# A change to a kernel

A Trainium2 kernel in raw Bass. Each change is traced through the code before it is run; then its result is given, and at the end why.

## The inputs

From the reference program:

~~~python
kernel_name = 'mk_adaln_d1_jaxref_r4_9c84b6'
~~~

The reference program's inputs, by name, type and shape:

~~~text
L0_attn_X: float32 [4, 512, 512]
L0_attn_W_in: float32 [1536, 512]
L0_attn_b_in: float32 [1536]
L0_attn_W_out: float32 [512, 512]
L0_attn_b_out: float32 [512]
L0_ffn_gate_w: float32 [64, 512]
L0_ffn_gu_w: float32 [64, 256, 512]
L0_ffn_dp_w: float32 [64, 512, 128]
L0_ffn_sh_gate_w: float32 [128, 512]
L0_ffn_sh_up_w: float32 [128, 512]
L0_ffn_sh_down_w: float32 [512, 128]
L0_ffn_sh_gate1_w: float32 [1, 512]
L0_c: float32 [4, 512]
L0_wmod: float32 [512, 3072]
~~~

## The kernel

This version passes the check below. Parts that the changes do not touch are left out, as marked.

~~~python
from contextlib import ExitStack
import numpy as np
import concourse.bass as bass
from concourse import mybir
ALU = mybir.AluOpType
ACT = mybir.ActivationFunctionType
F32 = mybir.dt.float32
BF16 = mybir.dt.bfloat16
I32 = mybir.dt.int32
U32 = mybir.dt.uint32
P = 128
BATCH = 4
SEQ = 512
D = 512
KC = D // P
TPB = SEQ // P
TOKENS = BATCH * SEQ
TILES = TOKENS // P
ROT = D // 2
HALF = ROT // 2
EXPERTS = 64
TOPK = 8
INNER = 128
EV = EXPERTS + 1
GU = 2 * INNER
WROW = KC * GU + D
WSLOTS = 4
SLOT_COLS = TOKENS // P
PAIRS = TOKENS * TOPK
XW = D + EXPERTS
EXPERT_TILES = TOKENS * TOPK // P + EXPERTS
PLAN = EXPERT_TILES + 8
ROUND = 8
AHEAD = 7
YBUFS = 4
# ... lines 36 to 47 stand in the diff
ROOT_GUESS = 1.8348545e-20
C_ID, C_TRI, C_TRI65, C_FLAT = 0, 128, 256, 256 + EV
CONSTS = C_FLAT + PLAN
# ... lines 51 to 56 stand in the diff
    def mark(self, ins):
        ins.then_inc(self.sem, 1)
        self.n += 1
        return self.start + self.n
def build(nc, x_in, w_in, b_col, b_row, w_out, b_out, gates, experts, c_t, w_mod, tables, rope_rows,
          rope_cols, out):
    slots = nc.dram_tensor("slot_table", [P * EXPERTS * SLOT_COLS, 1], I32)
    h2_rows = nc.dram_tensor("h2_rows", [TOKENS, XW], F32)
    y_rows = nc.dram_tensor("y_rows", [PAIRS, D], F32)
    h2t_kept = nc.dram_tensor("h2t_kept", [P, KC * SEQ], F32)
    mod_rows = nc.dram_tensor("mod_rows", [BATCH, NMOD * D], F32)
    ctx = ExitStack()
    with ctx:
        def sb(name, shape, dt=F32):
            return ctx.enter_context(nc.sbuf_tensor(name, shape, dt))
        def sem(name):
            return ctx.enter_context(nc.semaphore(name))
        x = sb("x", [P, TILES * D])
        front = sb("front", [P, KC * NMOD * D])
        region = [front[:, i * KC * D:(i + 1) * KC * D] for i in range(NMOD)]
# ... lines 77 to 87 left out
        wqkv = sb("wqkv", [P, KC * 3 * D])
        win = wqkv[:, :].rearrange("p (k e) -> p k e", k=KC)
# ... lines 90 to 105 left out
        ident = const[:, C_ID:C_ID + P]
# ... lines 107 to 111 left out
        pair = sb("pair", [P, TILES, TOPK], I32)
        first_row = sb("first_row", [P, EXPERTS], I32)
# ... lines 114 to 119 left out
        mean_var = sb("mean_var", [P, TILES, 2])
        rstd = sb("rstd", [P, TILES])
        shift = sb("shift", [P, TILES])
        std = sb("std", [P, TILES])
# ... lines 124 to 135 left out
        replaced = sb("replaced", [P, TPB, EXPERTS])
        mask = sb("mask", [P, TPB, EV], BF16)
        seen = sb("seen", [P, TPB + 1, EV], BF16)
        etop = sb("etop", [P, TPB, EXPERTS])
        wtok = sb("wtok", [P, TPB, EXPERTS])
# ... lines 141 to 144 left out
        gate_sh = sb("gate_sh", [P, TILES])
        rank_i = sb("rank_i", [P, TPB, EXPERTS], I32)
        rank_c = sb("rank_c", [P, TPB, EXPERTS], I32)
        key = sb("key", [P, TPB, EXPERTS])
        ktop = sb("ktop", [P, TILES, TOPK])
        spot = sb("spot", [P, TPB, TOPK], I32)
        spot_p = sb("spot_p", [P, TPB, TOPK], I32)
        spot_c = sb("spot_c", [P, TPB, TOPK], I32)
        place = [sb(f"place{i}", [P, TPB, TOPK], I32) for i in range(2)]
        arow = region[5][:, 0:D]
        count_f = sb("count_f", [EV, 1])
        count_i = sb("count_i", [EV, 1], I32)
        tiles_i = sb("tiles_i", [EV, 1], I32)
        tiles_f = sb("tiles_f", [EV, 1])
        col_step = sb("col_step", [EV, 1])
        cum = sb("cum", [EV, 1])
        past = sb("past", [EV, PLAN])
        plan_f = sb("plan_f", [1, 2, PLAN])
        plan = sb("plan", [1, 2, PLAN], I32)
        cum_i = sb("cum_i", [1, EV], I32)
        rounds_f = sb("rounds_f", [1, 1])
        rounds_i = sb("rounds_i", [1, 1], I32)
        xg = [front[:, i * XW:(i + 1) * XW] for i in range(ROUND)]
        gid = sb("gid", [P, ROUND], I32)
        sid = sb("sid", [P, ROUND], I32)
        wgt = sb("wgt", [P, ROUND])
# ... lines 171 to 181 stand in the diff
                 + [qcos[:, :], qsin[:, :], shared_act[:, :], shared_inter[:, :]]
                 + [shared_w[:, i * D:(i + 1) * D] for i in range(3)] + [region[5][:, i * D:(i + 1) * D] for i in (2, 3)])
        early = [early[k * TILES:(k + 1) * TILES] for k in range(EARLY)]
        assert all(len(e) == TILES for e in early)
        modr = [h2[0:BATCH, 0:3, :], h2T[0:BATCH, 0:3, :]]
        bout_r = h2[0:BATCH, 3, :]
# ... lines 188 to 194 stand in the diff
        s_cT = sem("s_cT")
        s_small = sem("s_small")
        s_wmod_part = [sem(f"s_wmod0_{k}") for k in range(KC)]
        s_wmod = [sem(f"s_wmod{i}") for i in range(NMOD)]
        s_x0 = sem("s_x0")
        s_x1 = sem("s_x1")
        s_xrest = sem("s_xrest")
        s_win = [sem("s_win_q"), sem("s_win_k"), sem("s_win_v")]
        s_att = sem("s_att")
        s_late = sem("s_late")
        s_modw = sem("s_modw")
        s_rows_a = sem("s_rows_a")
        s_rows_b = sem("s_rows_b")
        s_rows_g = sem("s_rows_g")
        s_prefill = sem("s_prefill")
        s_h2w = sem("s_h2w")
        s_kept = sem("s_kept")
        s_again = sem("s_again")
        s_scat = [sem("s_scat0"), sem("s_scat1")]
# ... lines 214 to 277 left out
        s_place = sem("s_place")
        s_cnt = sem("s_cnt")
        s_ntile = sem("s_ntile")
        s_cum = sem("s_cum")
        s_past = sem("s_past")
        s_flat = sem("s_flat")
        s_plan = sem("s_plan")
        s_w = sem("s_w")
        s_xg = [sem(f"s_xg{i}") for i in range(ROUND)]
        s_gid = sem("s_gid")
        s_sid = sem("s_sid")
        s_wgt = sem("s_wgt")
        s_T = sem("s_T")
        s_xT = sem("s_xT")
        s_G = sem("s_G")
        s_sl = sem("s_sl")
        s_in = sem("s_in")
        s_I = sem("s_I")
        s_iT = sem("s_iT")
# ... lines 297 to 305 stand in the diff
        s_pre = sem("s_pre")
        s_pool_sum = sem("s_pool_sum")
        s_row3 = sem("s_row3")
        s_out = sem("s_out")
        x_view = x_in.rearrange("(b i p) d -> b p i d", i=TPB, p=P)
        out_view = out.rearrange("(g p) d -> p g d", p=P)
        x_tiles = x[:, :].rearrange("p (g d) -> p g d", g=TILES)
        h2_view = h2_rows[:, 0:D].rearrange("(b i p) d -> b p i d", i=TPB, p=P)
        w_view = h2_rows[:, D:XW].rearrange("(b i p) e -> b p i e", i=TPB, p=P)
        y_view = y_rows[:, :].rearrange("(g p k) d -> g p k d", p=P, k=TOPK)
        def x_at(g):
            return x[:, bass.ds(g * D, D)]
        def mod_row(m, b):
            return mod_rows[b, m * D:(m + 1) * D].unsqueeze(0).to_broadcast([P, D])
        def apart(eng):
            eng.nop(nofuse=True)
        FIRST_TURN = (3, 5, 6, 7)
        LAST = BATCH - 1
        KEPT, HELD = 1, 2
# ... lines 325 to 329 left out
        HT = TPB // 2
        def finish_h2(eng, b, tiles=range(TPB)):
            eng.wait_ge(s_rows_b, 32 * (b + 1))
            eng.wait_ge(s_tpC, KC * (b + 1))
            for i in tiles:
                eng.tensor_tensor(h2[:, i, :], h2[:, i, :], rows_b[:, 0, :], ALU.mult).then_inc(s_h2m, 1)
                eng.wait_ge(s_h2m, TPB * b + i + 1)
                eng.tensor_tensor(h2[:, i, :], h2[:, i, :], rows_b[:, 1, :], ALU.add).then_inc(s_h2, 1)
        def rounds_used(eng):
            return eng.value_load(rounds_i[0:1, 0:1], min_val=0, max_val=ROUNDS - 1) + 1
        block = ctx.enter_context(nc.Block())
        @block.sync
        def _(sp):
# ... lines 343 to 345 left out
            sp.dma_start(x_tiles[:, 0:TPB, :], x_view[0]).then_inc(s_x0, 16)
# ... lines 347 to 369 left out
            def store_rows(half):
                sp.wait_ge(s_modr, half + 1)
                sp.dma_start(mod_rows[:, :].rearrange("b (m d) -> b m d", m=NMOD)[:, 3 * half:3 * half + 3, :],
                             modr[half]).then_inc(s_modw, 16)
                sp.wait_ge(s_modw, 16 * (half + 1))
            store_rows(0)
            load_rows_a(0)
            sp.dma_start(x_tiles[:, TPB:2 * TPB, :], x_view[1]).then_inc(s_x1, 16)
            for m in range(3, NMOD):
                load_wmod(m)
            for b in range(2, BATCH):
                sp.dma_start(x_tiles[:, b * TPB:(b + 1) * TPB, :], x_view[b]).then_inc(s_xrest, 16)
# ... lines 382 to 387 left out
            sp.dma_start(slots[:, :].rearrange("(p c) w -> p (c w)", p=P), tbl[:, 0:EXPERTS * SLOT_COLS]).then_inc(s_prefill, 16)
# ... lines 389 to 409 left out
            def load_w(e):
                slot = (e & (WSLOTS - 1)) * WROW
                sp.dma_start(wqkv[:, bass.ds(slot, WROW)], experts[bass.ds(e, 1)].rearrange("o p w -> (o p) w")).then_inc(s_w, 16)
# ... lines 413 to 431 left out
            picks_in(2)
            load_table(2)
            picks_in(3)
            for i in range(3, len(PARTS)):
                load_table(i)
            sp.wait_ge(s_plan, 2)
            def next_w(e):
                done = sp.value_load(cum_i[0:1, bass.ds(e - WSLOTS, 1)], min_val=1, max_val=EXPERT_TILES)
                sp.wait_ge(s_d, done)
                apart(sp)
                sp.wait_ge(s_w, 16 * e - 16)
                apart(sp)
                load_w(e)
            def all_landed(e):
                tiles = sp.value_load(cum_i[0:1, e:e + 1], min_val=e, max_val=EXPERT_TILES)
                for j, landed in enumerate(s_sc):
                    sp.wait_ge(landed, ((tiles + (YBUFS - 1 - j)) >> (YBUFS.bit_length() - 1)) * 16)
                    apart(sp)
            def read_early(k, groups):
# ... lines 451 to 458 stand in the diff
                next_w(e)
# ... lines 460 to 495 stand in the diff
            pool.iota(tbl[:, :], pattern=[[0, DUMMY_COL + 1]], base=PAIRS, channel_multiplier=0).then_inc(s_fill, 1)
            pool.iota(pair[:, :, :], pattern=[[P * TOPK, TILES], [1, TOPK]], base=0, channel_multiplier=TOPK).then_inc(s_fill, 1)
            pool.iota(first_row[:, :], pattern=[[TOKENS, EXPERTS]], base=0, channel_multiplier=0).then_inc(s_fill, 1)
            def put_pair(b, i, k, done):
                pool.indirect_dma_start(
                    out=slots[:, :], out_offset=bass.IndirectOffsetOnAxis(ap=place[b % 2][:, i, k:k + 1], axis=0),
                    in_=pair[:, b * TPB + i, k:k + 1], in_offset=None).then_inc(done, 16)
            def scatter(b, first, last):
                pool.wait_ge(s_place, b + 1)
                for n in range(first, last):
                    put_pair(b, n // TOPK, n % TOPK, s_scat[b % 2])
            def scatter_picks(i, tiles):
                for k in PICKS[i]:
                    for n in tiles:
                        put_pair(LAST, n, k, s_scat_last[i])
            def landed(b, n):
                pool.wait_ge(s_scat[b % 2], 16 * (TOPK * TPB * (b // 2) + n))
            pool.wait_ge(s_rows_a, 48)
            for i in range(TPB):
# ... lines 515 to 518 left out
                pool.tensor_tensor(x_at(i), x_at(i), rows_a[:, 2, :], ALU.add).then_inc(s_first_res, 1)
                pool.wait_ge(s_first_res, 2 * i + 2)
                pool.tensor_tensor(x_at(i), x_at(i), res_t, ALU.add).then_inc(s_res, 1)
# ... lines 522 to 532 left out
            def gather(t, s):
                if not (isinstance(t, int) and t < ROUND):
                    pool.wait_ge(s_T, t - ROUND + 1)
                    pool.wait_ge(s_wgt, t - ROUND + 1)
                apart(pool)
                pool.indirect_dma_start(
                    out=xg[s], out_offset=None, in_=h2_rows[:, :],
                    in_offset=bass.IndirectOffsetOnAxis(ap=gid[:, s:s + 1], axis=0),
                    bounds_check=TOKENS - 1, oob_is_err=False).then_inc(s_xg[s], 16)
            def put_rows(t, s):
                pool.wait_ge(s_sid, t + 1)
                pool.wait_ge(s_y, t + 1)
                apart(pool)
# ... lines 546 to 558 left out
            first_gathers(range(0, 3))
            pool.wait_ge(s_scat_last[0], 16 * TPB * len(PICKS[0]))
            scatter_picks(2, range(TPB))
            first_gathers(range(3, 5))
            pool.wait_ge(s_scat_last[1], 16 * TPB * len(PICKS[1]))
            scatter_picks(3, range(TPB))
            first_gathers(range(5, AHEAD))
            def round_pool(r):
                for s in range(ROUND):
                    for n in ([AHEAD, AHEAD + 1] if s == 0 else [s + AHEAD + 1] if s + 1 < ROUND else []):
                        pool.wait_ge(s_gid, r * ROUND + n + 1)
                        gather(r * ROUND + n, n % ROUND)
                    put_rows(r * ROUND + s, s)
            round_pool(0)
            used = rounds_used(pool)
            with pool.Fori(1, ROUNDS) as r:
                with pool.If(r < used):
                    round_pool(r)
            for n in range(AHEAD):
# ... lines 578 to 584 stand in the diff
            sc.wait_ge(s_cT, 16)
            sc.activation(silu_c[:, :], cT[:, :], ACT.Silu).then_inc(s_silu, 1)
            def norm1(b):
                sc.wait_ge(s_mv, b + 1)
                if b:
                    sc.wait_ge(s_tpA, KC * b)
                    sc.wait_ge(s_res, TPB * b)
                for i in range(TPB):
                    sc.activation(xn[:, i, :], x_at(b * TPB + i), ACT.Identity, bias=shift[:, b * TPB + i:b * TPB + i + 1],
                                  scale=rstd[:, b * TPB + i:b * TPB + i + 1]).then_inc(s_xn, 1)
            def turned_h(b, part=range(KC)):
                sc.wait_ge(s_modv, 1)
                if b:
                    sc.wait_ge(s_q, KC * b)
                for c in part:
                    sc.wait_ge(s_tpA, KC * b + c + 1)
                    at = c * BATCH + b
                    sc.activation(hT[:, c, :], bank[c % 2 if b else FIRST_TURN[c]][:, :], ACT.Identity, bias=firstc[:, at:at + 1],
                                  scale=firstc[:, KC * BATCH + at:KC * BATCH + at + 1]).then_inc(s_hT, 1)
# ... lines 604 to 613 left out
            def take_q(b, part=range(KC)):
# ... lines 615 to 618 left out
                for c in part:
# ... lines 620 to 629 left out
            def turned_h2(b, part=range(KC)):
# ... lines 631 to 636 left out
                for c in part:
# ... lines 638 to 706 left out
            def take_x(t, s):
                sc.wait_ge(s_T, t + 1)
# ... lines 709 to 716 left out
            def own_pairs(t, r, s):
                col = sc.value_load(plan[0:1, 0, bass.ds(t, 1)], min_val=0, max_val=DUMMY_COL)
# ... lines 719 to 721 left out
                e = ((col >> (SLOT_COLS.bit_length() - 1)) + (EXPERTS - 1)) & (EXPERTS - 1)
                sc.activation(wgt[:, s:s + 1], xg[s][:, bass.ds(e + D, 1)], ACT.Copy).then_inc(s_wgt, 1)
                sc.activation(sid[:, s:s + 1], tbl[:, bass.ds(col, 1)], ACT.Copy).then_inc(s_sid, 1)
            def round_act(r):
                for s in range(ROUND):
                    take_x(r * ROUND + s + 2, s + 2)
                    if not isinstance(r, int):
                        pass
                    elif s + 1 < ROUND:
                        sc.wait_ge(s_tbl[PART_OF_TILE[s]], 16)
                    else:
                        for i in range(3, len(PARTS)):
                            sc.wait_ge(s_tbl[i], 16)
                    own_pairs(r * ROUND + s, r, s)
                    silu(r * ROUND + s, s)
            take_x(0, 0)
            take_x(1, 1)
            sc.wait_ge(s_plan, 2)
            round_act(0)
            used = rounds_used(sc)
# ... lines 742 to 747 stand in the diff
                ve.wait_ge(t.sem, t.mark(ins))
            t0 = Tally(s_v)
            ve.memset(ones_bf[:, :], 1.0).then_inc(s_cst, 1)
            ve.memset(ones1[:, :], 1.0).then_inc(s_cst, 1)
            step(t0, ve.memset(heads[:, :], 0.0))
            for i in range(TPB):
                ve.memset(heads[i * QUAD:i * QUAD + 1, :], 1.0).then_inc(s_cst, 1)
            ve.memset(mask[:, :, 0:1], 1.0).then_inc(s_cst, 1)
            ve.memset(seen[:, TPB, :], 0.0).then_inc(s_cst, 1)
            def one_over_root(t, n, to, last, cols=slice(0, TPB)):
                step(t, ve.tensor_scalar(to.bitcast(I32), var[:, n, cols].bitcast(I32), 1, 0x7fffffff,
                                         ALU.logical_shift_right, ALU.bitwise_xor))
                step(t, ve.tensor_scalar(to, to, ROOT_GUESS, None, ALU.mult))
                for i in range(3):
                    step(t, ve.scalar_tensor_tensor(out=corr[:, n, cols], in0=to, scalar=-0.5, in1=to, op0=ALU.mult, op1=ALU.mult))
                    step(t, ve.tensor_tensor(corr[:, n, cols], corr[:, n, cols], var[:, n, cols], ALU.mult))
                    done = ve.scalar_tensor_tensor(out=to, in0=corr[:, n, cols], scalar=1.5, in1=to, op0=ALU.add, op1=ALU.mult)
                    if last is None or i < 2:
                        step(t, done)
                    else:
                        done.then_inc(last, 1)
# ... lines 769 to 773 left out
            def stats1(b, t=None, tiles=range(TPB)):
# ... lines 775 to 778 left out
                for i in range(TPB):
                    ve.wait_ge(s_vl, a - TPB + 1 + i)
                    apart(ve)
                    c = t.mark(ve.bn_aggr(mean_var[:, b * TPB + i, :], stats[:, i, :]))
                ve.wait_ge(s_vl, c)
                step(t, ve.tensor_scalar(var[:, 0, :], mean_var[:, at, 1], LN_EPS, None, ALU.add))
# ... lines 785 to 788 left out
            def residual(b, tiles=range(TPB)):
                for i in tiles:
# ... lines 791 to 795 left out
                    ve.scalar_tensor_tensor(out=res_t, in0=rows_a[:, 1, :], scalar=std[:, g:g + 1], in1=xn[:, i, :],
                                            op0=ALU.add, op1=ALU.mult).then_inc(s_pres, 1)
                    ve.wait_ge(s_pres, g - TPB + 1)
                    ve.scalar_tensor_tensor(out=x_at(g), in0=res_t, scalar=mean_var[:, g, 0:1], in1=rows_a[:, 2, :],
                                            op0=ALU.add, op1=ALU.add).then_inc(s_res, 1)
# ... lines 801 to 805 left out
            t0.mark(ve.tensor_copy(first[0], mod_bank[0]))
            step(t0, ve.tensor_scalar(first[1], mod_bank[1], 1.0, None, ALU.add))
# ... lines 808 to 810 left out
            def away_from_zero(m, to):
# ... lines 812 to 819 left out
                step(t0, ve.tensor_scalar(mod_t[2], mod_t[0], -1.0, None, ALU.add))
# ... lines 821 to 823 left out
            step(t0, ve.tensor_tensor(mod_t[0], bout_r, first[0], ALU.add))
            t0.mark(ve.tensor_tensor(modr[0][:, 1, :], modr[0][:, 0, :], first[1], ALU.mult))
# ... lines 826 to 829 left out
            def keys_values(b, tiles=range(TPB), between=None):
                for i in tiles:
# ... lines 832 to 836 left out
                    t.mark(ve.tensor_tensor(kb, bank[2][:, :], bias_kv[:, 0, :], ALU.add))
# ... lines 838 to 843 left out
                    step(t, ve.tensor_tensor(kb[:, 0:ROT], kb[:, 0:ROT], rope_t[:, 0:ROT], ALU.add))
# ... lines 845 to 848 left out
                    step(t, ve.tensor_tensor(vb, bank[3][:, :], bias_kv[:, 1, :], ALU.add))
# ... lines 850 to 853 left out
            def key_roots(b):
# ... lines 855 to 861 left out
                assert t.n == VA - 6 * TPB, t.n
            def rope_queries(b):
# ... lines 864 to 874 left out
                ve.tensor_tensor(qT[:, 1, :], qT[:, 1, :], rope_q[1], ALU.add).then_inc(s_qro, 1)
                assert t.n == VQ - 1, t.n
# ... lines 877 to 894 left out
            def spots(b, at, t):
                step(t, ve.tensor_scalar(spot[:, at, :], ktop[:, b * TPB:(b + 1) * TPB, :][:, at, :], -1.0, None, ALU.add))
# ... lines 897 to 899 left out
            def places(b):
# ... lines 901 to 906 left out
                step(t, ve.tensor_tensor(rank_c[:, :, :], rank_i[:, :, :],
                                         first_row[:, :].unsqueeze(1).to_broadcast([P, TPB, EXPERTS]), ALU.bitwise_or))
                ve.scalar_tensor_tensor(out=key[:, :, :], in0=rank_c[:, :, :], scalar=1.0, in1=mask[:, :, 1:EV],
                                        op0=ALU.add, op1=ALU.mult).then_inc(s_key, 1)
# ... lines 911 to 917 left out
                assert t.n == VD, t.n
            def weights(b):
# ... lines 920 to 926 left out
                step(t, ve.tensor_scalar(sh1[:, :], esh[:, :], 1.0, None, ALU.add))
                ve.reciprocal(gate_sh[:, b * TPB:(b + 1) * TPB], sh1[:, :]).then_inc(s_gate, 1)
                step(t, ve.reciprocal(rsum[:, :], esum[:, :]))
                ve.tensor_tensor(wtok[:, :, :], wtok[:, :, :], rsum[:, :].unsqueeze(2).to_broadcast([P, TPB, EXPERTS]),
                                 ALU.mult).then_inc(s_wt, 1)
            VB = 3 * TPB + 12
            def add_x(b, i, t=None):
# ... lines 934 to 940 left out
                step(t, ve.tensor_tensor(g, bank[4 + i % 2][:, :], g, ALU.add))
                ve.nop().then_inc(s_or, 1)
                step(t, ve.bn_stats(stats2[:, i, :], g))
                apart(ve)
                step(t, ve.bn_aggr(mean_var2[:, i, :], stats2[:, i, :]))
            def roots2(b):
                t = Tally(s_vb, VB * b + 3 * TPB)
                step(t, ve.tensor_scalar(var[:, 1, :], mean_var2[:, :, 1], LN_EPS, None, ALU.add))
# ... lines 949 to 951 left out
                assert t.n == VB - 3 * TPB
            def roots2_half(b, j, t):
                at = slice(HT * j, HT * j + HT)
                step(t, ve.tensor_scalar(var[:, 1, at], mean_var2[:, at, 1], LN_EPS, None, ALU.add))
# ... lines 956 to 958 left out
            def choose_half(b, j, t):
# ... lines 960 to 975 left out
                for i in range(TPB)[at]:
                    step(t, ve.tensor_tensor(seen[:, i + 1, :], seen[:, i, :], mask[:, i, :], ALU.add))
# ... lines 978 to 980 left out
            def places_half(b, j, t):
# ... lines 982 to 989 left out
                step(t, ve.tensor_tensor(rank_c[:, at, :], rank_i[:, at, :],
                                         first_row[:, :].unsqueeze(1).to_broadcast([P, HT, EXPERTS]), ALU.bitwise_or))
                ve.scalar_tensor_tensor(out=key[:, at, :], in0=rank_c[:, at, :], scalar=1.0, in1=mask[:, at, 1:EV],
                                        op0=ALU.add, op1=ALU.mult).then_inc(s_key, 1)
# ... lines 994 to 999 left out
            def choose(b):
# ... lines 1001 to 1008 left out
                apart(ve)
# ... lines 1010 to 1017 left out
                for i in range(TPB):
                    step(t, ve.tensor_tensor(seen[:, i + 1, :], seen[:, i, :], mask[:, i, :], ALU.add))
                    ve.nop().then_inc(s_mask, 1)
                assert t.n == VC, t.n
# ... lines 1022 to 1030 left out
            def shared_sum(b, tiles=range(TPB)):
                for i in tiles:
                    g = b * TPB + i
                    ve.wait_ge(s_shd, g + 1)
                    ve.scalar_tensor_tensor(out=x_at(g), in0=bank[down_banks[b][i]][:, :], scalar=gate_sh[:, g:g + 1],
                                            in1=x_at(g), op0=ALU.mult, op1=ALU.add).then_inc(s_sht, 1)
            def tokens(t, n):
                col = ve.value_load(plan[0:1, 0, bass.ds(t, 1)], min_val=0, max_val=DUMMY_COL)
                if not (isinstance(t, int) and t < ROUND):
                    ve.wait_ge(s_T, t - ROUND + 1)
# ... lines 1041 to 1056 left out
            t0.mark(ve.tensor_scalar(modr[1][:, 0, :], mod_bank[4], 1.0, None, ALU.add))
# ... lines 1058 to 1067 left out
            for b in range(BATCH):
# ... lines 1069 to 1094 left out
                else:
# ... lines 1096 to 1112 left out
                    step(t0, ve.tensor_scalar(count_f[:, :], count_i[:, :], float(P - 1), None, ALU.add))
# ... lines 1114 to 1118 left out
                    step(t0, ve.tensor_scalar(col_step[:, :], tiles_f[:, :], -1.0, float(SLOT_COLS), ALU.mult, ALU.add))
# ... lines 1120 to 1122 left out
                    t0.mark(ve.tensor_copy(cum_i[:, :], bank[6][0:1, 8:8 + EV]))
                    step(t0, ve.tensor_scalar(rounds_f[:, :], bank[6][0:1, 8 + EV - 1:8 + EV], -1.0, None, ALU.add))
# ... lines 1125 to 1129 left out
                    t0.mark(ve.tensor_tensor(plan_f[:, 0, :], bank[7][0:1, 0:PLAN], const[0:1, C_FLAT:C_FLAT + PLAN], ALU.add))
# ... lines 1131 to 1142 left out
                    ve.wait_ge(s_sht, TILES)
            def gated(t, s):
                ve.wait_ge(s_wgt, t + 1)
# ... lines 1146 to 1151 left out
            def take_y(t, r, s):
                ve.wait_ge(s_d, t + 1)
                if not (isinstance(t, int) and t < YBUFS):
                    ve.wait_ge(s_sc[s % YBUFS], 16 * (ROUND // YBUFS) * r + 16 * (s // YBUFS))
                ve.tensor_copy(yb[s % YBUFS], bank[4 + s % 2][:, :]).then_inc(s_y, 1)
            def take_inter(t, s):
                ve.wait_ge(s_I, t + 1)
                if not (isinstance(t, int) and t < 2):
                    ve.wait_ge(s_d, t - 1)
                ve.tensor_copy(iT[s % 2], bank[6 + s % 2][:, 0:P]).then_inc(s_iT, 1)
            LISTS = [(), (5,), (6,), (7, 8), (9, 10), (11, 12), (13,), (14,)]
            def first_lists(s):
                for n in LISTS[s]:
                    if n < AHEAD:
                        first_tokens([n])
                    else:
                        if n == AHEAD:
                            for i in range(3, len(PARTS)):
                                ve.wait_ge(s_tbl[i], 16)
                        tokens(n, n % ROUND)
            def round_ve(r):
                for s in range(ROUND):
                    t = r * ROUND + s
                    if isinstance(r, int):
                        first_lists(s)
                    else:
                        tokens(t + AHEAD, (s + AHEAD) % ROUND)
                    if not (isinstance(t, int) and t < 1):
                        take_inter(t - 1, (s - 1) % 2)
                    gated(t, s)
                    if not (isinstance(t, int) and t < 2):
                        take_y(t - 2, r if s >= 2 else r - 1, (s - 2) % ROUND)
            round_ve(0)
            used = rounds_used(ve)
            with ve.Fori(1, ROUNDS) as r:
                with ve.If(r < used):
                    round_ve(r)
            take_inter(used * ROUND - 1, ROUND - 1)
# ... lines 1190 to 1221 stand in the diff
            def modulate(m, chunks=range(KC)):
                for k in chunks:
                    if m == 0:
                        pe.wait_ge(s_wmod_part[k], 16)
                    elif k == 0:
                        pe.wait_ge(s_wmod[m], 16)
                    mm = pe.matmul(mod_bank[m], silu_c[:, k * BATCH:(k + 1) * BATCH], wmod[m][:, k, :],
                                   start=(k == 0), stop=(k == KC - 1), tile_position=(0, QUAD if m == 1 else 0))
                if k == KC - 1:
                    mm.then_inc(s_mod, 1)
            def modulate_side_by_side(ms):
                for m in ms:
                    pe.wait_ge(s_wmod[m], 16)
                for k in range(KC):
                    for m in ms:
                        q = (NMOD - 1 - m) * QUAD
                        mm = pe.matmul(mod_bank[m], silu_c[:, k * BATCH:(k + 1) * BATCH], wmod[m][:, k, :],
                                       start=(k == 0), stop=(k == KC - 1), tile_position=(0, q))
                        if k == KC - 1:
                            mm.then_inc(s_mod_late, 1)
# ... lines 1242 to 1247 left out
            for c in range(KC):
                for i in range(TPB):
                    if c == 0:
                        pe.wait_ge(s_xn, i + 1)
                    mm = pe.transpose(bank[FIRST_TURN[c]][:, i * P:(i + 1) * P], xn[:, i, c * P:(c + 1) * P], ident)
                mm.then_inc(s_tpA, 1)
            pe.wait_ge(s_first, 1)
            for m in range(2):
                for c in range(KC):
                    at = (m * KC + c) * BATCH
                    mm = pe.transpose(bank[2][:, at:at + BATCH], first[m][:, c * P:(c + 1) * P], ident[0:BATCH, 0:BATCH])
            mm.then_inc(s_modT, 1)
            modulate(2, range(2, KC))
            def turn_h(b, part=range(KC)):
                for c in part:
# ... lines 1263 to 1268 left out
                    for i in range(TPB):
                        if c == 0:
                            pe.wait_ge(s_xn, TPB * b + i + 1)
                        mm = pe.transpose(bank[c % 2][:, i * P:(i + 1) * P], xn[:, i, c * P:(c + 1) * P], ident)
                    mm.then_inc(s_tpA, 1)
            def keys_values(b, *groups):
# ... lines 1275 to 1278 left out
                for i, j in groups or [(i, j) for i in range(TPB) for j in range(2)]:
                    if i or b:
                        pe.wait_ge(s_kvr, 2 * TPB * b + 2 * (i - 1) + j + 1)
                    for k in range(KC):
                        if b == 0 and i == 0:
                            pe.wait_ge(s_hT, k + 1)
                        mm = pe.matmul(bank[2 + j][:, :], hT[:, k, i * P:(i + 1) * P],
                                       win[:, k, (j + 1) * D:(j + 2) * D], start=(k == 0), stop=(k == KC - 1))
                    mm.then_inc(s_kv, 1)
            def queries(b, part=range(KC)):
                for c in part:
# ... lines 1290 to 1293 left out
                    for k in range(KC):
                        mm = pe.matmul(bank[4 + c % 2][:, :], win[:, k, c * P:(c + 1) * P], hT[:, k, :],
                                       start=(k == 0), stop=(k == KC - 1))
                    mm.then_inc(s_q, 1)
            def sum_keys(b):
# ... lines 1299 to 1302 left out
                for i in range(TPB):
                    at = slice(i * QUAD, (i + 1) * QUAD)
                    mm = pe.matmul(bank[7][at, :], krn[:, i:i + 1].to_broadcast([P, QUAD]), kv[:, i, :], start=True, stop=True,
                                   tile_position=(0, i * QUAD))
                    mm.then_inc(s_ar, 1)
            def turn_sums(b):
# ... lines 1309 to 1314 left out
                for c in range(KC):
                    mm = pe.matmul(bank[6][:, c:c + 1], arow[:, c * P:(c + 1) * P], heads[:, :], start=True, stop=True)
                mm.then_inc(s_as, 1)
            def project(b, i):
# ... lines 1319 to 1324 left out
                for k in range(KC):
                    mm = pe.matmul(bank[4 + i % 2][:, :], qT[:, k, i * P:(i + 1) * P], woa[:, k, :],
                                   start=(k == 0), stop=(k == KC - 1))
                mm.then_inc(s_o, 1)
            def turn_h2(b, part=range(KC)):
# ... lines 1330 to 1333 left out
                for c in part:
                    if c >= 2:
                        pe.wait_ge(s_h2T, KC * b + c - 1)
                    for i in range(TPB):
                        mm = pe.transpose(bank[c % 2][:, i * P:(i + 1) * P], h2[:, i, c * P:(c + 1) * P], ident)
                    mm.then_inc(s_tpC, 1)
            def score(b):
# ... lines 1341 to 1344 left out
                for i in range(TPB):
                    for k in range(KC):
                        mm = pe.matmul(bank[7][:, i * EV:(i + 1) * EV], h2T[:, k, i * P:(i + 1) * P], gate_w[:, k, :],
                                       start=(k == 0), stop=(k == KC - 1))
                    mm.then_inc(s_g, 1)
            def turn_h2_half(b, j):
# ... lines 1351 to 1353 left out
                for c in range(KC):
                    for i in range(HT):
                        o = HT * P * (c % 2) + i * P
                        mm = pe.transpose(bank[c // 2][:, o:o + P], h2[:, HT * j + i, c * P:(c + 1) * P], ident)
                    if c % 2:
                        mm.then_inc(s_tpC, 1)
            def score_half(b, j):
# ... lines 1361 to 1363 left out
                for i in range(HT * j, HT * j + HT):
                    for k in range(KC):
                        mm = pe.matmul(bank[7][:, i * EV:(i + 1) * EV], xn[:, k, i * P:(i + 1) * P], gate_w[:, k, :],
                                       start=(k == 0), stop=(k == KC - 1))
                    mm.then_inc(s_g, 1)
            def shared_gate_up(b, halves=range(2)):
# ... lines 1370 to 1379 left out
                for j in halves:
                    for k in range(KC):
                        at = k * GU + j * INNER
                        mm = pe.matmul(bank[gate_banks[b] + j][:, :], shared_w[:, at:at + INNER], h2T_of[b][:, k, :],
                                       start=(k == 0), stop=(k == KC - 1))
                if j == 1:
                    mm.then_inc(s_shg, 1)
# ... lines 1387 to 1424 left out
            for m in range(2):
                for c in range(KC):
                    at = (m * KC + c) * BATCH
                    mm = pe.transpose(bank[0][:, at:at + BATCH], modr[1][:, m, c * P:(c + 1) * P], ident[0:BATCH, 0:BATCH])
            mm.then_inc(s_modT, 1)
# ... lines 1430 to 1482 left out
            def turn(t, r, s):
                pe.wait_ge(s_xg[s], 16 * (r + 1))
                if not (isinstance(t, int) and t < 2):
                    pe.wait_ge(s_xT, t - 1)
                for k in range(KC):
                    mm = pe.transpose(bank[s % 2][:, k * P:(k + 1) * P], xg[s][:, k * P:(k + 1) * P], ident)
                mm.then_inc(s_T, 1)
            def gate_up(t, s, w):
                for k in range(KC):
                    mm = pe.matmul(bank[2 + s % 2][:, 0:GU], xT[s % 4][:, k, :], wqkv[:, bass.ds(w + k * GU, GU)],
                                   start=(k == 0), stop=(k == KC - 1))
                mm.then_inc(s_G, 1)
            def down(t, s, w):
                pe.wait_ge(s_iT, t + 1)
                if not (isinstance(t, int) and t < 2):
                    pe.wait_ge(s_y, t - 1)
                pe.matmul(bank[4 + s % 2][:, :], iT[s % 2], wqkv[:, bass.ds(w + KC * GU, D)],
                          start=True, stop=True).then_inc(s_d, 1)
            def turn_inter(t, s):
# ... lines 1502 to 1504 left out
                pe.transpose(bank[6 + s % 2][:, 0:P], inter[s % 2], ident).then_inc(s_I, 1)
            kept = [pe.alloc_register(n) for n in ("pe_last_but_one_at", "pe_last_at", "pe_next_at", "pe_next_loads")]
            def expert_of(t):
                e = pe.value_load(plan[0:1, 1, bass.ds(t, 1)], min_val=1, max_val=EXPERTS)
                return (e & (WSLOTS - 1)) * WROW, e * 16
            def round_pe(r):
                again = not isinstance(r, int)
                w, loaded = {}, {}
                if again:
                    for i in range(3):
                        w[i - 2] = pe.snap(kept[i], min_val=0, max_val=(WSLOTS - 1) * WROW)
                    loaded[0] = pe.snap(kept[3], min_val=16, max_val=16 * EXPERTS)
                else:
                    w[0], loaded[0] = expert_of(r * ROUND)
                for s in range(ROUND):
# ... lines 1520 to 1526 left out
                    w[s + 1], loaded[s + 1] = expert_of(t + 1)
                    if not again and s == 1:
                        pe.wait_ge(s_sht, TILES)
                    if again or t >= 1:
                        turn_inter(t - 1, (s - 1) % 2)
                    if again or t >= 2:
                        down(t - 2, (s - 2) % 2, w[s - 2])
                for i in range(3):
                    pe.reg_mov(kept[i], w[ROUND - 2 + i])
                pe.reg_mov(kept[3], loaded[ROUND])
            pe.wait_ge(s_plan, 2)
            pe.wait_ge(s_shi, BATCH)
            turn(0, 0, 0)
            turn(1, 0, 1)
            round_pe(0)
            used = rounds_used(pe)
            with pe.Fori(1, ROUNDS) as r:
                with pe.If(r < used):
                    round_pe(r)
            end = used * ROUND
# ... lines 1547 to 1566 stand in the diff
    c[:, C_TRI:C_TRI + P] = np.triu(np.ones((P, P)), 1)
    c[:EV, C_TRI65:C_TRI65 + EV] = np.triu(np.ones((EV, EV)))
    c[:, C_FLAT:C_FLAT + PLAN] = np.arange(PLAN)
    inv = (1.0 / np.float32(10000.0) ** (np.arange(0, ROT, 2, dtype=np.float32) / np.float32(ROT))).astype(np.float32)
    freqs = np.arange(SEQ, dtype=np.float32)[:, None] * inv[None, :]
    cos = np.cos(freqs.astype(np.float64)).astype(np.float32)
    sin = np.sin(freqs.astype(np.float64)).astype(np.float32)
    by_row = lambda a: np.ascontiguousarray(a.reshape(TPB, P, ROT).transpose(1, 0, 2))
    rows = np.stack([by_row(np.concatenate([cos, cos], 1)), by_row(np.concatenate([-sin, sin], 1))])
    cols = np.ascontiguousarray(np.stack([cos.T, sin.T]))
    return c, rows, cols
def _layout(i):
    g = {n: np.asarray(a) for n, a in i.items()}
    order = np.concatenate([np.arange(0, ROT, 2), np.arange(1, ROT, 2), np.arange(ROT, D)])
    qkv = np.concatenate([order, D + order, 2 * D + order])
    chunks = lambda a: np.ascontiguousarray(a.reshape(KC, P, -1).transpose(1, 0, 2))
    w_in = chunks(g["L0_attn_W_in"][qkv].T)
    b_in = g["L0_attn_b_in"][qkv]
    w_out = chunks(g["L0_attn_W_out"].T[order])
    gates = chunks(np.concatenate([g["L0_ffn_sh_gate1_w"], g["L0_ffn_gate_w"]]).T)
# ... lines 1587 to 1599 left out
def kernel(**inputs):
# ... lines 1601 to 1604 left out
    for name, a in _layout(inputs).items():
        arrays[f"in_{name}"] = a
        args.append(nc.dram_tensor(f"in_{name}", a.shape, mybir.dt.from_np(a.dtype), kind="ExternalInput").ap())
# ... lines 1608 to 1611 left out
~~~

## The check

Each version is built for the chip and then run in the instruction-level simulator with its race detector on. The run must end, and the outputs must be finite and agree with the reference within bounds. A version can fail by a data race, a semaphore race, a deadlock, NaN or inf, wrong values, a read of memory that it has not written, or a refusal by the build. The simulator fills memory that was never written with NaN and refuses most reads of bytes that still belong to an earlier tile. The race detector takes semaphore waits and drains, with what follows from them, as order. Queue order serves between TensorE's matmuls and transposes, except in the row-tile case below; on another engine it does not order a compute instruction's write after an earlier compute instruction's read, whatever the distance. It also counts as data races, when nothing orders them, two engines on one PSUM bank and 32-partition quadrant, reads included; two matmuls from different row tiles of one tiling mode into one bank and quadrant; and two Pool instructions in which different Q7 cores both read or both write the same 16 partitions, the cores being counted from each operand's start partition. A wait on an engine's compute instruction covers its earlier compute instructions. Most reads of SBUF or PSUM bytes last written under another tensor's name are refused, padding included.

## Change 1, to the kernel above

~~~diff
--- before.py
+++ after.py
@@ -36,12 +36,12 @@
 ROUNDS = EXPERT_TILES // ROUND
 assert AHEAD <= ROUND == PLAN - EXPERT_TILES
 DUMMY_COL = EV * SLOT_COLS
-BACK = 5
-SOON = 2
-FIRST_SUMS = 2 * BACK
+HALVES = 10
+AHEAD_HALVES = HALVES - 1
+FIRST_ROWS = 8
 EARLY = 2
 LATE = TOPK - EARLY
-BY_PE = 4
+HALF_ROWS = LATE // 2
 NMOD = 6
 LN_EPS = 1e-5
 NEG = -3.0e38
@@ -51,6 +51,14 @@
 PICKS = [(7, 6, 5), (4, 3), (2, 1), (0,)]
 PARTS = [(1, 4), (4, 6), (6, 8), (8, 27), (27, 46), (46, EXPERTS + 1)]
 PART_OF_TILE = [0, 0, 0, 1, 1, 2, 2, 5]
+LOWER, UPPER = 1, 0
+READS = [(LOWER, g) for g in range(AHEAD_HALVES)] + [(UPPER, 0)]
+for g in range(1, TILES):
+    READS.append((UPPER, g))
+    if AHEAD_HALVES + g - 1 < TILES:
+        READS.append((LOWER, AHEAD_HALVES + g - 1))
+READ_AT = {half: n for n, half in enumerate(READS)}
+assert len(READ_AT) == 2 * TILES
 class Tally:
     def __init__(self, sem, start=0):
         self.sem, self.start, self.n = sem, start, 0
@@ -171,11 +179,9 @@
         xT = [h2T[:, i, :].rearrange("p (k t) -> p k t", k=KC) for i in range(4)]
         act, inter, iT = ([region[5][:, (2 * j + i) * P:(2 * j + i + 1) * P] for i in range(2)] for j in range(3))
         yb = [region[4][:, i * D:(i + 1) * D] for i in range(YBUFS)]
-        back_at = [((0, 1, 2), (9, 10, 11)), ((3, 4, 5), (12, 13, 14)), ((6, 7, 8), (23, 24, 25)),
-                   ((16, 17, 18), (26, 27, 28)), ((20, 21, 22), (29, 30, 31))]
-        back_half = [[(wqkv if h[0] >= 20 else front)[:, (h[0] % 20) * D:(h[0] % 20 + LATE // 2) * D]
-                      .rearrange("p (k d) -> p k d", k=LATE // 2) for h in halves] for halves in back_at]
-        back = [[half[:, k, :] for half in halves for k in range(LATE // 2)] for halves in back_half]
+        half_at = [9, 12, 23, 26, 29, 3, 0, 6, 20, 16]
+        half_rows = [(wqkv if a >= 20 else front)[:, (a % 20) * D:(a % 20 + HALF_ROWS) * D].rearrange("p (k d) -> p k d", k=HALF_ROWS)
+                     for a in half_at]
         early = ([wo[:, i, :] for i in range(4)] + [xn[:, i, :] for i in range(4)] + [h2[:, i, :] for i in range(4)]
                  + [rows_a[:, i, :] for i in range(3)] + [rows_b[:, i, :] for i in range(2)] + [bias_kv[:, i, :] for i in range(2)]
                  + [r[:, 2 * i:2 * i + 2, :].rearrange("p a c -> p (a c)") for r in (kcos, ksin) for i in range(2)]
@@ -188,7 +194,7 @@
         first = [h2T[0:BATCH, 3, :], shared_inter[0:BATCH, :]]
         mod_t = [shared_w[0:BATCH, i * D:(i + 1) * D] for i in range(3)]
         bank = [ctx.enter_context(nc.psum_tensor(f"bank{i}", [P, 512], F32)) for i in range(8)]
-        sum_bank = [bank[i] for i in (0, 1, 2, 3, 6)]
+        sum_bank = [bank[i] for i in (0, 1, 2, 3, 6, 7, 4, 5)]
         QUAD = P // TPB
         mod_bank = [bank[0][0:BATCH, :], bank[1][QUAD:QUAD + BATCH, :], bank[4][0:BATCH, :]] + [bank[6][q * QUAD:q * QUAD + BATCH, :] for q in (2, 1, 0)]
         s_const = sem("s_const")
@@ -297,9 +303,9 @@
         s_d = sem("s_d")
         s_y = sem("s_y")
         s_sc = [sem(f"s_sc{i}") for i in range(YBUFS)]
-        s_fl = [[sem(f"s_fl{i}a"), sem(f"s_fl{i}b")] for i in range(BACK)]
+        s_half = [sem(f"s_half{i}") for i in range(HALVES)]
         s_early = [sem(f"s_early{k}") for k in range(EARLY)]
-        s_esum = sem("s_esum")
+        s_taken = sem("s_taken")
         s_ft = sem("s_ft")
         s_fm = sem("s_fm")
         s_fo = sem("s_fo")
@@ -451,8 +457,19 @@
                 all_landed(EXPERTS - (TOPK - 1 - k))
                 for g in groups:
                     sp.dma_start(early[k][g], y_view[g, :, TOPK - 1 - k, :]).then_inc(s_early[k], 16)
-            def read_back(g, h):
-                sp.dma_start(back_half[g % BACK][h], y_view[g, :, h * LATE // 2:(h + 1) * LATE // 2, :]).then_inc(s_fl[g % BACK][h], 16)
+            def read_half(n):
+                h, g = READS[n]
+                sp.dma_start(half_rows[n % HALVES], y_view[g, :, h * HALF_ROWS:(h + 1) * HALF_ROWS, :]).then_inc(s_half[n % HALVES], 16)
+            def through_down(e):
+                done = sp.value_load(cum_i[0:1, e:e + 1], min_val=1, max_val=EXPERT_TILES)
+                sp.wait_ge(s_d, done)
+                apart(sp)
+            def through_gathered(used, first, last):
+                sp.wait_ge(s_wgt, used * ROUND + last + 1 - ROUND)
+                apart(sp)
+                for s in range(first, min(last + 1, AHEAD)):
+                    sp.wait_ge(s_xg[s], used * 16 + 16)
+                    apart(sp)
             with sp.Fori(WSLOTS + 1, EXPERTS - 3) as e:
                 next_w(e)
             for e in range(EXPERTS - 3, EV):
@@ -460,36 +477,37 @@
                 n = e - (EXPERTS - 3)
                 read_early(n // 2, range(TILES // 2 * (n % 2), TILES // 2 * (n % 2 + 1)))
             all_landed(EXPERTS - LATE // 2)
-            for g in range(3):
-                read_back(g, 1)
-            for g in range(3, BACK):
-                done = sp.value_load(cum_i[0:1, EXPERTS - BACK + g:EXPERTS - BACK + g + 1], min_val=1, max_val=EXPERT_TILES)
-                sp.wait_ge(s_d, done)
-                apart(sp)
-                read_back(g, 1)
-            def refill_second(g):
-                sp.wait_ge(s_row3, g - BACK + 1)
-                sp.wait_ge(s_pre, g - BACK + 1)
-                read_back(g, 1)
+            for n in range(3):
+                read_half(n)
+            used = rounds_used(sp)
+            through_down(EXPERTS - 2)
+            read_half(3)
+            through_down(EXPERTS - 1)
+            read_half(4)
+            through_gathered(used, 2, 5)
+            read_half(5)
+            sp.wait_ge(s_T, used * ROUND + 2)
+            apart(sp)
+            through_gathered(used, 0, 2)
+            read_half(6)
+            through_gathered(used, 5, 7)
+            read_half(7)
+            sp.wait_ge(s_d, used * ROUND)
+            apart(sp)
             sp.wait_ge(s_w, 16 * EXPERTS)
-            for g in range(BACK, BACK + SOON):
-                refill_second(g)
-            used = rounds_used(sp)
+            read_half(8)
             for landed in s_sc:
                 sp.wait_ge(landed, used * (16 * ROUND // YBUFS))
             apart(sp)
-            for g in range(BACK):
-                read_back(g, 0)
-                if 1 <= g <= BACK - SOON:
-                    refill_second(BACK + SOON + g - 1)
-            for g in range(TILES):
-                if g + BACK < TILES:
+            read_half(9)
+            for n in range(HALVES, len(READS)):
+                h, g = READS[n - HALVES]
+                if h == LOWER:
+                    sp.wait_ge(s_row3, g + 1)
+                    sp.wait_ge(s_pre, g + 1)
+                else:
                     sp.wait_ge(s_ft, g + 1)
-                    read_back(g + BACK, 0)
-                    if g >= BACK:
-                        refill_second(g + BACK)
-                sp.wait_ge(s_fo, g + 1)
-                sp.dma_start(out_view[:, g:g + 1, :], x_tiles[:, g:g + 1, :]).then_inc(s_out, 16)
+                read_half(n)
             sp.wait_ge(s_out, 16 * TILES)
         @block.gpsimd
         def _(pool):
@@ -578,7 +596,8 @@
                 pool.wait_ge(s_xg[n], used * 16 + 16)
             for k in range(EARLY):
                 pool.wait_ge(s_early[k], 16 * TILES)
-            for g in range(FIRST_SUMS, TILES):
+            for g in range(TILES):
+                pool.wait_ge(s_pre, g + 1)
                 pool.tensor_tensor(early[0][g], early[0][g], early[1][g], ALU.add).then_inc(s_pool_sum, 1)
         @block.scalar
         def _(sc):
@@ -742,6 +761,9 @@
             with sc.Fori(1, ROUNDS) as r:
                 with sc.If(r < used):
                     round_act(r)
+            for g in range(TILES):
+                sc.wait_ge(s_fo, g + 1)
+                sc.dma_start(out_view[:, g:g + 1, :], x_tiles[:, g:g + 1, :]).then_inc(s_out, 16)
         @block.vector
         def _(ve):
             def step(t, ins):
@@ -1190,32 +1212,25 @@
             take_y(used * ROUND - 2, used - 1, ROUND - 2)
             take_y(used * ROUND - 1, used - 1, ROUND - 1)
             tf = Tally(s_fm)
-            def late_pair(g, into):
-                part = back[g % BACK]
-                ve.wait_ge(s_fl[g % BACK][1], 16 * (g // BACK + 1))
-                step(tf, ve.tensor_tensor(part[4], part[4], part[5], ALU.add))
-                ve.tensor_tensor(into[g], into[g], part[4], ALU.add).then_inc(s_pre, 1)
-            def early_pair(g):
-                ve.tensor_tensor(early[0][g], early[0][g], early[1][g], ALU.add).then_inc(s_esum, 1)
+            def lower_pair(g):
+                n = READ_AT[LOWER, g]
+                part = half_rows[n % HALVES]
+                ve.wait_ge(s_half[n % HALVES], 16 * (n // HALVES + 1))
+                step(tf, ve.tensor_tensor(part[:, 1, :], part[:, 1, :], part[:, 2, :], ALU.add))
+                ve.tensor_tensor(early[1][g], early[1][g], part[:, 1, :], ALU.add).then_inc(s_pre, 1)
             for k in range(EARLY):
                 ve.wait_ge(s_early[k], 16 * TILES)
-            for g in range(BACK):
-                late_pair(g, early[1])
-            ve.wait_ge(s_pre, BACK)
-            for g in range(FIRST_SUMS):
-                early_pair(g)
+            for g in range(AHEAD_HALVES):
+                lower_pair(g)
             for g in range(TILES):
-                if g < FIRST_SUMS:
-                    ve.wait_ge(s_esum, g + 1)
-                else:
-                    ve.wait_ge(s_pool_sum, g - FIRST_SUMS + 1)
-                if g >= BACK:
-                    late_pair(g, early[0])
-                    ve.wait_ge(s_pre, g + 1)
+                ve.wait_ge(s_pool_sum, g + 1)
                 ve.wait_ge(s_ft, g + 1)
-                step(tf, ve.tensor_tensor(early[0][g], early[0][g], sum_bank[g % BACK][:, :], ALU.add))
+                ve.tensor_tensor(early[0][g], early[0][g], sum_bank[g % FIRST_ROWS][:, :], ALU.add).then_inc(s_taken, 1)
+                ve.wait_ge(s_taken, g + 1)
                 step(tf, ve.tensor_tensor(early[0][g], early[0][g], rows_g[:, g // TPB, :], ALU.mult))
                 ve.tensor_tensor(x_at(g), x_at(g), early[0][g], ALU.add).then_inc(s_fo, 1)
+                if AHEAD_HALVES + g < TILES:
+                    lower_pair(AHEAD_HALVES + g)
         @block.tensor
         def _(pe):
             pe.wait_ge(s_silu, 1)
@@ -1547,20 +1562,29 @@
             turn_inter(end - 1, 1)
             for n in range(2):
                 down(end - 2 + n, n, pe.snap(kept[n], min_val=0, max_val=(WSLOTS - 1) * WROW))
-            def late_row(g, k):
-                pe.wait_ge(s_fl[g % BACK][k // (LATE // 2)], 16 * (g // BACK + 1))
-                return pe.matmul(sum_bank[g % BACK][:, :], ident, back[g % BACK][k], start=(k == BY_PE - 1), stop=(k == BY_PE - 2))
+            def first_row(g):
+                n = READ_AT[LOWER, g]
+                if g >= FIRST_ROWS:
+                    pe.wait_ge(s_taken, g - FIRST_ROWS + 1)
+                pe.wait_ge(s_half[n % HALVES], 16 * (n // HALVES + 1))
+                pe.matmul(sum_bank[g % FIRST_ROWS][:, :], ident, half_rows[n % HALVES][:, 0, :], start=True, stop=False).then_inc(s_row3, 1)
+            def upper_rows(g):
+                n = READ_AT[UPPER, g]
+                pe.wait_ge(s_half[n % HALVES], 16 * (n // HALVES + 1))
+                for k in range(HALF_ROWS):
+                    mm = pe.matmul(sum_bank[g % FIRST_ROWS][:, :], ident, half_rows[n % HALVES][:, k, :], start=False, stop=(k == HALF_ROWS - 1))
+                mm.then_inc(s_ft, 1)
             pe.wait_ge(s_xT, end + 2)
             apart(pe)
-            for g in range(BACK):
-                late_row(g, BY_PE - 1).then_inc(s_row3, 1)
+            for g in range(FIRST_ROWS):
+                if g == FIRST_ROWS - 2:
+                    pe.wait_ge(s_y, end)
+                    apart(pe)
+                first_row(g)
             for g in range(TILES):
-                if g >= BACK:
-                    pe.wait_ge(s_fo, g - BACK + 1)
-                    late_row(g, BY_PE - 1).then_inc(s_row3, 1)
-                for k in range(BY_PE - 2):
-                    late_row(g, k)
-                late_row(g, BY_PE - 2).then_inc(s_ft, 1)
+                upper_rows(g)
+                if 1 <= g and g + FIRST_ROWS - 1 < TILES:
+                    first_row(g + FIRST_ROWS - 1)
 def _constants():
     c = np.zeros((P, CONSTS), np.float32)
     c[:, C_ID:C_ID + P] = np.eye(P)
~~~

### Trace

1. The diff, hunk by hunk.
- Constants: BACK, SOON, FIRST_SUMS and BY_PE go. HALVES=10, AHEAD_HALVES=9, FIRST_ROWS=8 and HALF_ROWS=3 come.
- `READS`, `READ_AT`: an order for 32 half reads.
- `half_at`, `half_rows`: ten 3·D buffers in `front` and `wqkv`.
- `sum_bank`: eight banks, now with 7, 4 and 5.
- Semaphores: `s_half[10]` replaces the ten `s_fl`, and `s_taken` replaces `s_esum`. The count is unchanged.
- SP: `read_half`, `through_down`, `through_gathered`, and a new refill loop. Output DMAs leave SP.
- Pool: all 16 early sums, each after `s_pre`.
- ACT: the output DMAs.
- VE: `lower_pair`, `s_taken`, new final loop.
- PE: `first_row`, `upper_rows`, and an `s_y` wait before banks 4 and 5.

2. `READS`. LOWER 0..8 are n=0..8 and UPPER 0 is n=9. For g=1..7, UPPER g is n=8+2g and LOWER g+8 is n=9+2g, so LOWER 15 is n=23. UPPER 8..15 are n=24..31. That makes 32 distinct entries and the assert holds. Every row is covered: early takes 7 and 6, LOWER (h=1) takes 3:6, UPPER (h=0) takes 0:3. In LOWER, index 0 (row 3) goes to PE and indices 1, 2 (rows 4, 5) to VE. Each of the eight picks is summed once.

3. Is the DRAM data complete when read? `read_early` pairs row 7 with expert 57 and row 6 with expert 58, so row j needs experts up to 64-j. Rows 3..5 need 61, which is `all_landed(EXPERTS - LATE // 2)`, ahead of n=0. The first UPPER read is n=9, after every `s_sc` reaches `used * (16 * ROUND // YBUFS)` = 32·used. All later reads follow it on SP. Closed.

4. Buffers in `wqkv`. WROW = 4·256+512 = 1536 = 3·D, so 20, 23, 26, 29 are weight slots 0, 1, 2, 3, which hold experts 64, 61, 62, 63. n=2 (slot 1) follows `all_landed(61)`. n=3 (slot 2) follows `through_down(62)` and n=4 (slot 3) follows `through_down(63)`. n=8 (slot 0) follows `sp.wait_ge(s_d, used * ROUND)` and `s_w` at 16·64. The last `down`, tile end-1, is what brings `s_d` to end, and every gate_up precedes it on PE. Closed, except that the expert value of padding tiles is made on left-out lines.

5. Buffers in `front`. `xg` takes 8·576 = 4608 = 9·D columns, so 9 and 12 lie outside it. n=5 at 3·D covers columns 1536..3071, which are xg slots 2..5. n=6 at 0 covers slots 0..2, since 1535/576 is 2.66. n=7 at 6·D covers 3072..4607, slots 5..7. The three calls (2,5), (0,2), (5,7) match.

6. Can a gather still write, or an engine still read, those slots? In a round Pool gathers r·8+7 to r·8+14, so after the last round slots 0..6 hold tiles end..end+6 and slot 7 holds end-1. Slot s thus reaches 16·(used+1), the value in `sp.wait_ge(s_xg[s], used * 16 + 16)` for s<7. ACT's read of slot s is tile end-8+s, and `s_wgt` ≥ end+last-7 covers it for all slots up to last; with used=1, last=2 the value is 3. PE's turns of those tiles are covered because `take_x(t+2)` waits `s_T` before `own_pairs(t)`. Slot 7's gather is ordered through PE's wait on `s_xg[7]`.

7. Turns run two ahead: turn(end) reads xg[0] and turn(end+1) reads xg[1]. `through_gathered(used, 0, 2)` alone would miss them. The line before it, `sp.wait_ge(s_T, used * ROUND + 2)`, covers both. Slots 2..6 of the surplus gathers are never turned. Closed.

8. n=9 at 16 covers yb[0..2]. The `s_sc` waits mean every scatter out of yb has landed, and each scatter waited `s_y`. Closed.

9. Refills. n=10 enters slot 0 after `s_row3` ≥ 1 and `s_pre` ≥ 1. n=18 follows LOWER 8: `s_row3` ≥ 9, `s_pre` ≥ 9. n=19 follows UPPER 0: `s_ft` ≥ 1. n=21 follows LOWER 9 at 10, and n=31 follows LOWER 14 at 15. `s_pre` sits on the VE add that reads index 1, and index 2 was read by the stepped add before it. `s_row3` sits on the matmul that reads index 0. `s_ft` sits on the last of three in-order matmuls. All reads of a slot are finished before its refill.

10. Could `s_half` mix increments? A slot's next DMA is issued only after its consumers have passed their waits, so one DMA per semaphore is in flight. Slot 1 reads 16 for n=1, 32 for n=11, 48 for n=21, 64 for n=31, matching `16 * (n // HALVES + 1)`. Closed.

11. Deadlock? n=18 (UPPER 5) needs first_row(8), which PE issues after upper_rows(1), n=10, and `s_taken` ≥ 1. `s_taken` 1 needs lower pairs 0..8 (n≤8), Pool sum 0 (`s_pre` ≥ 1), and `s_ft` 1 (n=9). All are earlier. Middle: n=25 needs first_row(11), issued after upper_rows(4), n=16, with `s_taken` ≥ 4. Last: n=31 needs first_row(14), after upper_rows(7), n=22, and `s_taken` ≥ 7. first_row(15) comes after upper_rows(8), n=24, and reads n=23. VE's lower_pair(9) follows its trip 0 and needs n=11, free after `s_row3` and `s_pre` 2. No cycle.

12. PSUM. first_row(0..5) use banks 0, 1, 2, 3, 6, 7. Banks 0 and 1 are closed by `s_xT` ≥ end+2. Banks 6 and 7 were read by `take_inter`; `down` of end-1 waited `s_iT` ≥ end, so both are free, bank 7 included. Banks 2 and 3: VE's `gated` precedes its take_inter(end-1), whose `s_iT` PE has seen; the ACT read behind `gated` is ordered on left-out lines. Banks 4 and 5 are read by `take_y`, one `s_y` each, and `pe.wait_ge(s_y, end)` comes at g=6, before either is written.

13. Accumulation. first_row(g) has start=True over all 512 columns, and the upper rows have start=False in the same bank. By the Trainium skill's PSUM page a first matmul clears only its own bank's bits, so eight open groups in eight banks do not disturb each other. Reuse: first_row(8) waits `s_taken` ≥ 1, attached to the VE instruction that reads bank 0; first_row(15) waits 8. VE reads only after `s_ft`.

14. Pool and VE on the early buffers. Pool waits both `s_early`, then `s_pre` g+1 after VE wrote early[1][g]. VE waits `s_pool_sum` g+1 before its add, `s_taken` before the multiply and `s_fm` before the x add. Pool operands are full SBUF tiles starting at partition 0, so each Q7 core keeps its own partitions. Does the GPSIMD ban on PSUM bite? `early` holds no bank.

15. Output. ACT waits `s_fo` g+1, then sends x tile g. The DMA page allows HWDGE from ACT. `s_out` is waited only at its full 16·TILES, on SP. x is not written after `s_fo`.

16. Names. `def first_row(g)` shares a name with the SBUF tensor `first_row`, but it is local to the PE function; the tensor's printed uses are in Pool and VE. The moved `rounds_used(sp)` still follows `sp.wait_ge(s_plan, 2)`. The old semaphores' printed uses are all removed.

17. Weighing. No fault was found in ordering, slot arithmetic, bank reuse or row coverage. The riskiest access is n=6 into xg slots 0..2 under the two surplus turns; `sp.wait_ge(s_T, used * ROUND + 2)` closes it. Next is bank 4 at first_row(6), closed by the `s_y` wait. The forecast is a pass, with residual risk in the left-out lines.

Verdict before the run: it passes the check (chance of passing: 88 in 100).

### Result

The version passed the check.

## Why change 1 passed

A near version failed with a data race:

~~~text
RaceCondition: Single-core race (core 0)
WRITE(front) without proper synchronization with prior op READ(front) which is PE instruction #2191, but this WRITE is only synchronized with PE instructions through #2170. The current op is SDMA packets on HWDGE queue of SP (qSPDynamicHW) engines 0,1,2,3,4,5,6,7,8,9,10,11,12,13,14,15 (#170 on engine 0).
Prior Instruction I-6569 :  PE Matmult wait:S[s_xT]>=R[PE_tmp_6566] out=[dt.float32@bank0_set:[[512, 128], [1, 128]]] in=[dt.float32@const_set:[[521, 128], [1, 128]], dt.float32@front_set:[[12288, 128], [1, 128]]] start_tensor_calc=True stop_tensor_calc=True is_transpose=True tile_size=(128, 128) tile_position=(0, 0) 
[cut]
~~~

From that version to this one:

~~~diff
--- before.py
+++ after.py
@@ -180,5 +180,5 @@
         act, inter, iT = ([region[5][:, (2 * j + i) * P:(2 * j + i + 1) * P] for i in range(2)] for j in range(3))
         yb = [region[4][:, i * D:(i + 1) * D] for i in range(YBUFS)]
-        half_at = [9, 12, 23, 0, 26, 29, 3, 6, 20, 16]
+        half_at = [9, 12, 23, 26, 29, 3, 0, 6, 20, 16]
         half_rows = [(wqkv if a >= 20 else front)[:, (a % 20) * D:(a % 20 + HALF_ROWS) * D].rearrange("p (k d) -> p k d", k=HALF_ROWS)
                      for a in half_at]
@@ -481,15 +481,18 @@
                 read_half(n)
             used = rounds_used(sp)
+            through_down(EXPERTS - 2)
+            read_half(3)
+            through_down(EXPERTS - 1)
+            read_half(4)
+            through_gathered(used, 2, 5)
+            read_half(5)
+            sp.wait_ge(s_T, used * ROUND + 2)
+            apart(sp)
             through_gathered(used, 0, 2)
-            read_half(3)
-            through_down(EXPERTS - 2)
-            read_half(4)
-            through_down(EXPERTS - 1)
-            read_half(5)
-            through_gathered(used, 2, 5)
             read_half(6)
             through_gathered(used, 5, 7)
             read_half(7)
-            through_down(EXPERTS)
+            sp.wait_ge(s_d, used * ROUND)
+            apart(sp)
             sp.wait_ge(s_w, 16 * EXPERTS)
             read_half(8)
~~~

The easiest place to break is the half read into columns 0..1535 of `front`, which are `xg` slots 0..2. PE turns two tiles past the end: `take_x(r * ROUND + s + 2, s + 2)` reaches end and end+1, and `pe.wait_ge(s_xT, end + 2)` confirms both. Those transposes read `xg[0]` and `xg[1]`.

`through_gathered(used, 0, 2)` waits only for ACT's `s_wgt` on real tiles and for the surplus gathers in `s_xg`. Neither waits for the surplus transposes. `sp.wait_ge(s_T, used * ROUND + 2)` does.

The near version had `0` fourth in `half_at` and issued `read_half(3)` straight after `through_gathered(used, 0, 2)`. Its message names an SP-queue WRITE of `front` against a PE transpose reading `front` into bank 0, synchronized only through #2170 while the read is #2191. Bank 0 means an even tile, so the read is likely turn(end) on `xg[0]`; the message prints no column offset.

The rule, a DMA write needs a wait or an explicit drain covering every earlier read of the same bytes by an engine's compute instructions, comes from the check and the message. The passing version also replaces `through_down(EXPERTS)` by `s_d` at `used * ROUND`, which covers padding tiles; no message shows a fault there (not run separately).

On a chip. No chip run of this version is shown, and a pass in the simulator leaves that open.

The trace in hindsight. Step 7 decided it: it found that `through_gathered(used, 0, 2)` "alone would miss them", meaning the turns of end and end+1, and named the `s_T` wait; the near version's race confirms this. The recount agrees: LOWER 15 is n=23, n=21 waits 10, n=31 waits 15, n=25 needs `s_taken` 4, and `s_wgt` is 3 for used=1, last=2. Step 4 left the expert of padding tiles and step 12 left ACT's read behind `gated` to left-out lines; the pass settles both for the simulator's input only. Step 5 did not say who used columns 4608 to 7679 before n=0 and n=1; the pass shows no race there.

To carry over. When a DMA is moved onto buffers of a software pipeline that runs ahead, count each engine's surplus trips past the end, and check that a wait covers the last reader and not only the last gather and the last real tile.
